# A change to a kernel

A Trainium2 kernel in raw Bass. Each change is traced through the code before it is run; then its result is given, and at the end why.

## The inputs

The reference program's inputs, by name, type and shape:

~~~text
r_dense_x: float32 [2048, 128]
ids: int32 [2048, 26]
tbl_0: float32 [12500, 128]
tbl_1: float32 [1250, 128]
tbl_2: float32 [12500, 128]
tbl_3: float32 [125000, 128]
tbl_4: float32 [12500, 128]
tbl_5: float32 [12500, 128]
tbl_6: float32 [1000, 128]
tbl_7: float32 [12500, 128]
tbl_8: float32 [1000, 128]
tbl_9: float32 [1250, 128]
tbl_10: float32 [12500, 128]
tbl_11: float32 [1000, 128]
tbl_12: float32 [1000, 128]
tbl_13: float32 [1000, 128]
tbl_14: float32 [1000, 128]
tbl_15: float32 [1250, 128]
tbl_16: float32 [1250, 128]
tbl_17: float32 [1250, 128]
tbl_18: float32 [1250, 128]
tbl_19: float32 [1250, 128]
tbl_20: float32 [1250, 128]
tbl_21: float32 [1000, 128]
tbl_22: float32 [1000, 128]
tbl_23: float32 [1250, 128]
tbl_24: float32 [1000, 128]
tbl_25: float32 [1000, 128]
W_top1: float32 [479, 512]
b_top1: float32 [512]
W_top2: float32 [512, 256]
b_top2: float32 [256]
W_top3: float32 [256, 1]
~~~

## The kernel

This version passes the check below. Lines that stand in the diff are not repeated here, as marked.

~~~python
from contextlib import ExitStack
import numpy as np
import concourse.bass as bass
from concourse import mybir
from concourse.alu_op_type import AluOpType as ALU
ACT = mybir.ActivationFunctionType
F32 = mybir.dt.float32
F32R = mybir.dt.float32r
I32 = mybir.dt.int32
P = 128
B = 2048
# ... lines 12 to 20 stand in the diff
GATHERED = [f for f in range(F) if f not in ONE_HOT]
NO, NG = len(ONE_HOT), len(GATHERED)
# ... lines 23 to 28 stand in the diff
GROUP = 4
# ... lines 30 to 55 stand in the diff
        def sb(name, shape, dt=F32):
            return ctx.enter_context(nc.sbuf_tensor(name, shape, dt))
        def pb(name, shape):
            return ctx.enter_context(nc.psum_tensor(name, shape, F32))
        def sem(name):
# ... lines 61 to 70 stand in the diff
        warm = sb("warm", [P, 1])
        ident = sb("ident", [P, P])
        lower = sb("lower", [P, PK, PK])
        zs = sb("zs", [P, GS, Q])
        packed = [sb(f"packed{t}", [P, PK, NF]) for t in range(CT)]
        zt = sb("zt", [P, NZ + 1, CS])
        h1 = sb("h1", [P, T1, CS])
        h2 = sb("h2", [P, T2, CS])
        w1 = sb("w1", [P, NZ + 1, H1])
        w2 = sb("w2", [P, T1, H2])
        cols = sb("cols", [P, T1 + T2 + T2])
        y = sb("y", [P, TILES])
        stage = [b[:, a:a + n, :].rearrange("p a s -> p (a s)").rearrange("p (k d) -> p k d", k=KT)
# ... lines 84 to 97 stand in the diff
        s_raw = [sem(f"s_raw{j}") for j in range(NO)]
        s_w = sem("s_w")
        s_cols = sem("s_cols")
        s_out = sem("s_out")
        s_ident = sem("s_ident")
        s_const = sem("s_const")
        s_own = sem("s_own")
        s_high = sem("s_high")
        s_low = sem("s_low")
        s_unit = sem("s_unit")
        s_unit_used = sem("s_unit_used")
        s_tr = sem("s_tr")
        s_lk = sem("s_lk")
        s_turned = sem("s_turned")
        s_xdense = sem("s_xdense")
        s_gpart = sem("s_gpart")
        s_zero = sem("s_zero")
        s_zs = sem("s_zs")
        s_pack1 = sem("s_pack1")
        s_packed = sem("s_packed")
        s_ztps = sem("s_ztps")
# ... lines 119 to 193 stand in the diff
        @block.gpsimd
        def _(pool):
            def gather(n, g):
                for r in GROUPS[g]:
                    pool.indirect_dma_start(
                        rows[n % ROW_BUFS][:, r, :], None, t_[f"tbl_{GATHERED[r]}"],
                        bass.IndirectOffsetOnAxis(ap=gather_ids[:, n, r:r + 1], axis=0)
                    ).then_inc(s_rows[n % ROW_BUFS][g], 16)
            pool.iota(own_i[:, :], pattern=[[1, KT]], base=0, channel_multiplier=KT).then_inc(s_const, 1)
            pool.memset(ident[:, :], 0.0).then_inc(s_ident, 1)
            pool.memset(lower[:, :, :], 1.0).then_inc(s_const, 1)
            pool.wait_ge(s_ident, 1)
            pool.affine_select(out=ident[:, :], in_=ident[:, :], compare_op=ALU.not_equal, fill=1.0,
                               base=0, pattern=[[-1, P]], channel_multiplier=1).then_inc(s_ident, 1)
            pool.wait_ge(s_const, 2)
# ... lines 209 to 303 stand in the diff
                               ps_zt[0:ZT[-1][1], FULL * P:(FULL + 1) * P]).then_inc(s_zt, 1)
            def relu1(m, j):
                act.wait_ge(s_mlp, m * MLP_USES + j + 1)
                nc.scalar.activation(h1[:, j, :], mlp_bank(j)[:, 0:CS], ACT.Relu, bias=cols[:, j:j + 1]
                                     ).then_inc(s_act, 1)
            def relu2(m, j):
                act.wait_ge(s_mlp, m * MLP_USES + T1 + j + 1)
                nc.scalar.activation(h2[:, j, :], mlp_bank(T1 + j)[:, 0:CS], ACT.Relu,
                                     bias=cols[:, T1 + j:T1 + j + 1]).then_inc(s_act, 1)
            def keep_y(m):
                act.wait_ge(s_mlp, m * MLP_USES + MLP_USES)
                nc.scalar.copy(y[:, m * CT:(m + 1) * CT], mlp_bank(T1 + T2)[:, 0:CT]).then_inc(s_act, 1)
            def last_relu1(t, j):
                act.wait_ge(s_mlp, last(t) + j + 1)
                nc.scalar.activation(h1[:, j, t * P:(t + 1) * P], last1_bank(t, j), ACT.Relu, bias=cols[:, j:j + 1]
                                     ).then_inc(s_act, 1)
            def last_relu2(t, j):
                act.wait_ge(s_mlp, last(t) + T1 + j + 1)
                nc.scalar.activation(h2[:, j, t * P:(t + 1) * P], last2_bank(t, j), ACT.Relu,
# ... lines 323 to 401 stand in the diff
                for k in range(KT):
                    pe.wait_ge(s_unit, k + 1)
# ... lines 404 to 465 stand in the diff
                    pe.wait_ge(s_zt, m * CT + CT)
                    pe.wait_ge(s_densez, m * 16 + 16)
                if j >= 2:
                    pe.wait_ge(s_act, m * MLP_USES + j - 1)
                elif j == 0 and m > 0:
                    pe.wait_ge(s_act, m * MLP_USES)
                for k in range(NZ + 1):
                    r = ZT[k][1] if k < NZ else D
                    i = nc.tensor.matmul(mlp_bank(j)[:, 0:CS], w1[0:r, k, j * P:(j + 1) * P], zt[0:r, k, :],
                                         start=(k == 0), stop=(k == NZ))
                i.then_inc(s_mlp, 1)
            def layer2(m, j):
                pe.wait_ge(s_act, m * MLP_USES + T1)
                for k in range(T1):
                    i = nc.tensor.matmul(mlp_bank(T1 + j)[:, 0:CS], w2[:, k, j * P:(j + 1) * P], h1[:, k, :],
                                         start=(k == 0), stop=(k == T1 - 1))
                i.then_inc(s_mlp, 1)
            def layer3(m):
                pe.wait_ge(s_act, m * MLP_USES + T1 + T2)
                for t in range(CT):
                    for k in range(T2):
                        i = nc.tensor.matmul(mlp_bank(T1 + T2)[:, t:t + 1], h2[:, k, t * P:(t + 1) * P],
                                             cols[:, T1 + T2 + k:T1 + T2 + k + 1], start=(k == 0), stop=(k == T2 - 1))
# ... lines 489 to 496 stand in the diff
                    pe.wait_ge(s_act, last(t) + 1)
                for k in range(NZ + 1):
                    r = ZT[k][1] if k < NZ else D
                    i = nc.tensor.matmul(last1_bank(t, j), w1[0:r, k, j * P:(j + 1) * P], zt[0:r, k, t * P:(t + 1) * P],
                                         start=(k == 0), stop=(k == NZ))
                i.then_inc(s_mlp, 1)
            def last2(t, j):
                pe.wait_ge(s_act, last(t) + T1)
                for k in range(T1):
                    i = nc.tensor.matmul(last2_bank(t, j), w2[:, k, j * P:(j + 1) * P], h1[:, k, t * P:(t + 1) * P],
                                         start=(k == 0), stop=(k == T1 - 1))
                i.then_inc(s_mlp, 1)
            def last3():
                for t in range(CT):
                    pe.wait_ge(s_act, last(t + 1))
                    for k in range(T2):
                        i = nc.tensor.matmul(last3_bank()[:, t:t + 1], h2[:, k, t * P:(t + 1) * P],
                                             cols[:, T1 + T2 + k:T1 + T2 + k + 1], start=(k == 0), stop=(k == T2 - 1))
# ... lines 515 to 595 stand in the diff
                last2(1, j)
            last3()
def pair_row(a, b):
    f, g = min(a, b), max(a, b)
    return f * NF - f * (f + 1) // 2 + (g - f - 1)
def kernel(**inputs):
    import concourse.bacc as bacc
    from concourse.bass_utils import run_bass_kernel_spmd
    nc = bacc.Bacc("TRN2", target_bir_lowering=False, num_devices=1)
    x = {name: np.ascontiguousarray(a) for name, a in inputs.items()}
    slots = [(i, k) if i < k else (NF - 1 - i, NF - k) for k in range(1, PK + 1) for i in range(NF)]
    perm = [pair_row(ORDER[f], ORDER[g]) for f, g in slots] + list(range(PAIRS, PAIRS + D))
    arrays = {name: x[name] for name in ["W_top2"] + [f"tbl_{f}" for f in GATHERED]}
    for f in ONE_HOT:
        arrays[f"tbl_{f}"] = np.concatenate([x[f"tbl_{f}"], np.zeros((KT * P - ROWS, D), np.float32)])
    arrays["w1"] = x["W_top1"][perm]
    arrays["cols"] = np.ascontiguousarray(np.concatenate(
        [x["b_top1"].reshape(T1, P), x["b_top2"].reshape(T2, P), x["W_top3"].reshape(T2, P)]).T)
# ... lines 614 to 621 stand in the diff
    build(nc, t_, out)
    r = run_bass_kernel_spmd(nc, [{f"in_{n}": a for n, a in arrays.items()}], core_ids=[0])
    return r.results[0]["out_y"]
~~~

## The check

Each version is built for the chip and then run in the instruction-level simulator with its race detector on. The run must end, and the outputs must be finite and agree with the reference within bounds. A version can fail by a data race, a semaphore race, a deadlock, NaN or inf, wrong values, a read of memory that it has not written, or a refusal by the build. The simulator fills memory that was never written with NaN and refuses most reads of bytes that still belong to an earlier tile.

## Change 1, to the kernel above

~~~diff
--- before.py
+++ after.py
@@ -12,9 +12,6 @@
 D = 128
 F = 26
 TILES = B // P
-CT = 2
-CHUNKS = TILES // CT
-CS = CT * P
 Q = 32
 QUADS = P // Q
 ONE_HOT = [6, 8, 11, 12, 13, 14, 21, 22, 24, 25]
@@ -23,6 +20,14 @@
 ROWS = 1000
 KT = 8
 assert ROWS <= KT * P
+WIDE = (2, 4, 4, 4, 2)
+CHUNKS = len(WIDE)
+FROM = [sum(WIDE[:k]) for k in range(CHUNKS + 1)]
+XT = max(WIDE)
+assert FROM[-1] == TILES
+N = XT * P
+STEPS = [(k, i) for k in range(CHUNKS) for i in range(NO * WIDE[k] // XT)]
+STEP0 = [STEPS.index((k, 0)) for k in range(CHUNKS)] + [len(STEPS)]
 DENSE = 26
 ORDER = GATHERED + [DENSE] + ONE_HOT
 NF = F + 1
@@ -30,26 +35,40 @@
 GROUPS = [list(range(g, min(g + GROUP, NG))) for g in range(0, NG, GROUP)]
 NGR = len(GROUPS)
 GS = NF - 1
-ROW_BUFS = 3
+ROW_BUFS = 2
 PK = (NF - 1) // 2
 PAIRS = PK * NF
 ZT = [(s, min(P, PAIRS - s)) for s in range(0, PAIRS, P)]
 NZ = len(ZT)
 FULL = sum(n == P for _, n in ZT)
+CT = 2
+CS = CT * P
+MLPS = TILES // CT
 H1, H2 = 512, 256
 T1, T2 = H1 // P, H2 // P
 MLP_USES = T1 + T2 + 1
-LP = NO // 2
+assert PAIRS == NF * (NF - 1) // 2 and NO % 2 == 0
+RING = KT
+USE = 2
 LB = 3
-RING = 8
-UNITS = LP * KT
-USE = 2
-assert PAIRS == NF * (NF - 1) // 2 and NO % 2 == 0 and RING == KT and KT % USE == 0
-CUT = (0, 4, NO)
+IDS = 4
 PARTS = 2
-LEAD = (0, 2, 8, 14, 20)
 SPLIT = list(range(2, NO)) + [0, 1]
-LAST = (CHUNKS - 1) * MLP_USES
+LAST = (MLPS - 1) * MLP_USES
+def released():
+    use, half = "use", "half"
+    r = [(use, 0), (use, 2), (use, 8), (use, 14), (use, 20), (half, 1), (use, 28)]
+    for k in range(1, CHUNKS):
+        a, e = FROM[k], STEP0[k]
+        per = KT // USE
+        if k > 1:
+            r.append((half, (a - 1) * PARTS + 1))
+        r.append((use, (e + 4) * per))
+        if k + 1 < CHUNKS:
+            r += [(use, (e + 6) * per), (use, (e + 8) * per), (use, (e + 10) * per), (half, (a + 1) * PARTS + 1),
+                  (half, (a + 2) * PARTS + 1), (half, (a + 2) * PARTS + 2)]
+    assert len(r) == TILES * 2
+    return r
 def build(nc, t_, out):
     ctx = ExitStack()
     with ctx:
@@ -61,10 +80,10 @@
             return ctx.enter_context(nc.semaphore(name))
         gather_ids = sb("gather_ids", [P, TILES, NG], I32)
         rows = [sb(f"rows{b}", [P, NG, D]) for b in range(ROW_BUFS)]
-        xt = sb("xt", [P, CS, NF])
+        xt = sb("xt", [P, N, NF])
         dense_x = sb("dense_x", [P, CS])
-        ids = [sb(f"ids{h}", [P, CUT[h + 1] - CUT[h], CS], I32) for h in range(2)]
-        onehot = sb("onehot", [P, RING, 2, CS], F32R)
+        ids = [sb(f"ids{b}", [P, N], I32) for b in range(IDS)]
+        onehot = sb("onehot", [P, RING, N], F32R)
         table = sb("table", [P, NO, 2, KT, D], F32R)
         own_i = sb("own_i", [P, KT], I32)
         own = sb("own", [P, KT])
@@ -84,14 +103,13 @@
                  for b, a, n in ((h1, 0, T1), (zt, 0, NZ + 1), (w1, 0, 2), (w1, 2, 2), (w2, 0, T1))]
         RAWS = len(stage) - 2
         raw = [stage[j] if j < 2 else stage[2 + (j - 2) % RAWS] for j in range(NO)]
-        ps_lk = [pb(f"ps_lk{i}", [P, 2, CS]) for i in range(LB)]
-        ps_tr = pb("ps_tr", [P, 512])
+        ps_lk = [pb(f"ps_lk{i}", [P, N]) for i in range(LB)]
+        ps_tr = pb("ps_tr", [P, GROUP * P])
         ps_gram = pb("ps_gram", [P, Q, Q])
         ps_mlp = pb("ps_mlp", [P, 512])
         ps_zt = pb("ps_zt", [P, 512])
         s_gids = sem("s_gids")
-        s_ids = [sem(f"s_ids{h}") for h in range(2)]
-        s_ids_a = sem("s_ids_a")
+        s_ids = [sem(f"s_ids{b}") for b in range(IDS)]
         s_densex = sem("s_densex")
         s_densez = sem("s_densez")
         s_rows = [[sem(f"s_rows{b}_{g}") for g in range(NGR)] for b in range(ROW_BUFS)]
@@ -119,75 +137,86 @@
         s_zt = sem("s_zt")
         s_mlp = sem("s_mlp")
         s_act = sem("s_act")
-        s_carrier = {e: sem(f"s_carrier_{e}") for e in ("dve", "pool", "sp")}
-        def bank(c, i):
-            return ps_lk[(c * LP + i) % LB]
+        s_carrier = {e: sem(f"s_carrier_{e}") for e in ("dve", "sp")}
+        def chunk_of(n):
+            return max(k for k in range(CHUNKS) if FROM[k] <= n)
+        def slot(n):
+            a = (n - FROM[chunk_of(n)]) * P
+            return slice(a, a + P)
         def mlp_bank(n):
             return (ps_mlp, ps_zt)[n % 2]
         def last(t):
             return LAST + t * (T1 + T2)
         def last1_bank(t, j):
-            return ps_lk[j][:, 0, 0:P] if j < LB else (ps_lk[0][:, 1, 0:P], ps_mlp[:, 0:P])[t]
+            return ps_lk[j][:, 0:P] if j < LB else (ps_lk[0][:, CS:CS + P], ps_mlp[:, 0:P])[t]
         def last2_bank(t, j):
-            return ((ps_mlp, ps_zt)[j][:, 0:P], ps_lk[j][:, 1, 0:P])[t]
+            return ((ps_mlp, ps_zt)[j][:, 0:P], ps_lk[j][:, CS:CS + P])[t]
         def last3_bank():
-            return ps_lk[2][:, 0, :]
+            return ps_lk[2][:, 0:CT]
         block = ctx.enter_context(nc.Block())
         @block.sync
         def _(sp):
-            def load_first_ids():
-                sp.dma_start(ids[0][:, 0:2, :].rearrange("p a s -> p (a s)"),
-                             t_["ids_onehot"][0:1, 0:2 * CS].to_broadcast([P, 2 * CS])).then_inc(s_ids_a, 16)
-                sp.dma_start(ids[0][:, 2:CUT[1], :].rearrange("p a s -> p (a s)"),
-                             t_["ids_onehot"][0:1, 2 * CS:CUT[1] * CS].to_broadcast([P, (CUT[1] - 2) * CS])
-                             ).then_inc(s_ids[0], 16)
-            def load_ids(c, h):
-                if c > 0:
-                    sp.wait_ge(s_unit, (c - 1) * UNITS + CUT[h + 1] // 2 * KT)
+            def load_ids(e):
+                if e >= IDS:
+                    sp.wait_ge(s_unit, (e - IDS + 1) * KT)
                     sp.sem_inc(s_carrier["sp"], 1)
-                sp.dma_start(ids[h][:, :, :].rearrange("p a s -> p (a s)"),
-                             t_["ids_onehot"][c:c + 1, CUT[h] * CS:CUT[h + 1] * CS].to_broadcast(
-                                 [P, (CUT[h + 1] - CUT[h]) * CS])
-                             ).then_inc(s_ids[h], 16)
-            def load_dense_x(c):
-                if c > 0:
-                    sp.wait_ge(s_xdense, c)
+                sp.dma_start(ids[e % IDS][:, :], t_["ids_onehot"][e:e + 1, :].to_broadcast([P, N])
+                             ).then_inc(s_ids[e % IDS], 16)
+            def load_dense_x(m):
+                if m > 0:
+                    sp.wait_ge(s_xdense, m)
                     sp.sem_inc(s_carrier["sp"], 1)
-                sp.dma_start(dense_x[:, :], t_["dense"][:, c * CS:(c + 1) * CS]).then_inc(s_densex, 16)
-            def load_dense_z(c):
-                if c > 0:
-                    sp.wait_ge(s_mlp, (c - 1) * MLP_USES + T1)
+                sp.dma_start(dense_x[:, :], t_["dense"][:, m * CS:(m + 1) * CS]).then_inc(s_densex, 16)
+            def load_dense_z(m):
+                if m > 0:
+                    sp.wait_ge(s_mlp, (m - 1) * MLP_USES + T1)
                     sp.sem_inc(s_carrier["sp"], 1)
-                sp.dma_start(zt[:, NZ, :], t_["dense"][:, c * CS:(c + 1) * CS]).then_inc(s_densez, 16)
+                sp.dma_start(zt[:, NZ, :], t_["dense"][:, m * CS:(m + 1) * CS]).then_inc(s_densez, 16)
             def load_raw(j):
                 if j >= 2 + RAWS:
                     sp.wait_ge(s_low, j - RAWS - 2 + 1)
                 sp.dma_start(raw[j][:, :, :], t_[f"tbl_{ONE_HOT[j]}"].rearrange("(p k) d -> p k d", k=KT)
                              ).then_inc(s_raw[j], 16)
             sp.dma_start(gather_ids[:, :, :], t_["ids_gather"].rearrange("p (t f) -> p t f", t=TILES)).then_inc(s_gids, 16)
-            load_first_ids()
-            for j in range(4):
-                load_raw(j)
-            load_ids(0, 1)
-            for j in range(4, NO):
+            load_ids(0)
+            load_raw(0)
+            load_raw(1)
+            load_ids(1)
+            load_raw(2)
+            load_raw(3)
+            load_ids(2)
+            load_raw(4)
+            load_ids(3)
+            for j in range(5, NO):
                 load_raw(j)
             load_dense_x(0)
-            for h in range(2):
-                load_ids(1, h)
+            load_ids(4)
+            load_ids(5)
             sp.dma_start(cols[:, :], t_["cols"]).then_inc(s_cols, 16)
+            load_ids(6)
+            load_ids(7)
             sp.wait_ge(s_low, NO)
+            sp.sem_inc(s_carrier["sp"], 1)
             load_dense_z(0)
             sp.dma_start(w1[:, 0:FULL, :], t_["w1"][0:FULL * P, :].rearrange("(k p) n -> p k n", p=P)).then_inc(s_w, 16)
             sp.dma_start(w1[0:ZT[-1][1], FULL, :], t_["w1"][FULL * P:PAIRS, :]).then_inc(s_w, 16)
             sp.dma_start(w1[:, NZ, :], t_["w1"][PAIRS:PAIRS + D, :]).then_inc(s_w, 16)
             sp.dma_start(w2[:, :, :], t_["W_top2"].rearrange("(k p) n -> p k n", p=P)).then_inc(s_w, 16)
             load_dense_x(1)
-            for c in range(1, CHUNKS):
-                if c + 1 < CHUNKS:
-                    for h in range(2):
-                        load_ids(c + 1, h)
-                    load_dense_x(c + 1)
-                load_dense_z(c)
+            load_ids(8)
+            for k in range(1, CHUNKS - 1):
+                e, m = STEP0[k], FROM[k] // CT
+                for i in range(4, 14):
+                    load_ids(e + i)
+                    if i == 5:
+                        load_dense_x(m + 1)
+                    elif i == 9:
+                        load_dense_x(m + 2)
+                    elif i == 10:
+                        load_dense_z(m)
+                load_dense_z(m + 1)
+            load_ids(STEP0[-1] - 1)
+            load_dense_z(MLPS - 1)
             sp.wait_ge(s_act, LAST + CT * (T1 + T2) + 1)
             sp.dma_start(out.rearrange("(p t) o -> p (t o)", t=TILES), y[:, :]).then_inc(s_out, 16)
             sp.wait_ge(s_out, 16)
@@ -209,95 +238,102 @@
             pool.affine_select(out=lower[:, :, :], in_=lower[:, :, :], compare_op=ALU.is_gt, fill=0.0,
                                base=1, pattern=[[1, PK], [-1, PK]], channel_multiplier=0).then_inc(s_const, 1)
             pool.wait_ge(s_gids, 16)
-            for n in range(TILES):
-                for h in range(2):
-                    b = n * PARTS + h
-                    if 0 < b < len(LEAD):
-                        pool.wait_ge(s_unit_used, LEAD[b])
-                    elif b >= len(LEAD):
-                        pool.wait_ge(s_gpart, max(b - 2 * PARTS, 0) + 1)
-                    gather(n, 2 * h)
-                    gather(n, 2 * h + 1)
+            for b, (what, count) in enumerate(released()):
+                if count > 0:
+                    pool.wait_ge(s_unit_used if what == "use" else s_gpart, count)
+                gather(b // 2, 2 * (b % 2))
+                gather(b // 2, 2 * (b % 2) + 1)
         @block.vector
         def _(dve):
-            def make_units(c, lo, hi):
-                for u in range(lo, hi):
-                    i, k = divmod(u, KT)
-                    h = 0 if 2 * i < CUT[1] else 1
-                    if k == 0 and c == 0 and i < 2:
-                        dve.wait_ge((s_ids_a, s_ids[0])[i], 16)
-                    elif k == 0 and 2 * i in CUT:
-                        dve.wait_ge(s_ids[h], c * 16 + 16)
-                    if u % USE == 0 and c * UNITS + u >= RING:
-                        dve.wait_ge(s_unit_used, (c * UNITS + u - RING) // USE + 1)
-                    nc.vector.tensor_scalar(onehot[:, u % RING, :, :], ids[h][:, 2 * i - CUT[h]:2 * i + 2 - CUT[h], :],
-                                            own[:, k:k + 1], None, ALU.is_equal).then_inc(s_unit, 1)
-            def pack(c, t):
-                dve.wait_ge(s_gpart, (c * CT + t + 1) * PARTS)
-                if c * CT + t > 0:
-                    dve.wait_ge(s_packed, c * CT + t)
+            def make_units(e):
+                dve.wait_ge(s_ids[e % IDS], (e // IDS + 1) * 16)
+                for k in range(KT):
+                    if k % USE == 0 and e > 0:
+                        dve.wait_ge(s_unit_used, ((e - 1) * KT + k) // USE + 1)
+                    nc.vector.tensor_scalar(onehot[:, k, :], ids[e % IDS][:, :], own[:, k:k + 1], None, ALU.is_equal
+                                            ).then_inc(s_unit, 1)
+            def low(n):
+                j = SPLIT[n]
+                dve.wait_ge(s_high, n + 1)
+                nc.vector.tensor_tensor(table[:, j, 1, :, :], raw[j][:, :, :],
+                                        table[:, j, 0, :, :].bitcast(F32), ALU.subtract).then_inc(s_low, 1)
+            def pack(n):
+                dve.wait_ge(s_gpart, (n + 1) * PARTS)
+                if n > 0:
+                    dve.wait_ge(s_packed, n)
                     dve.sem_inc(s_carrier["dve"], 1)
                 nc.vector.transpose(zs[:, :, :], ps_gram[:, :, 0:GS].rearrange("p s g -> p g s")).then_inc(s_zs, 1)
-                dve.wait_ge(s_zs, c * CT + t + 1)
-                if c > 0:
-                    dve.wait_ge(s_ztps, (c - 1) * CT + t + 1)
-                nc.vector.tensor_copy(packed[t][:, :, :], zs[:, GS - 1:GS - 1 - PK:-1, NF - 1::-1][:, :, 0:NF]
+                dve.wait_ge(s_zs, n + 1)
+                if n >= CT:
+                    dve.wait_ge(s_ztps, n - CT + 1)
+                nc.vector.tensor_copy(packed[n % CT][:, :, :], zs[:, GS - 1:GS - 1 - PK:-1, NF - 1::-1][:, :, 0:NF]
                                       ).then_inc(s_pack1, 1)
-                dve.wait_ge(s_pack1, c * CT + t + 1)
+                dve.wait_ge(s_pack1, n + 1)
                 dve.sem_inc(s_carrier["dve"], 1)
-                nc.vector.copy_predicated(packed[t][:, :, 0:PK], lower[:, :, :].bitcast(I32), zs[:, 0:PK, 0:PK]
+                nc.vector.copy_predicated(packed[n % CT][:, :, 0:PK], lower[:, :, :].bitcast(I32), zs[:, 0:PK, 0:PK]
                                           ).then_inc(s_packed, 1)
             nc.vector.memset(ps_gram[:, :, :], 0.0).then_inc(s_zero, 1)
             dve.wait_ge(s_const, 1)
             nc.vector.tensor_copy(own[:, :], own_i[:, :]).then_inc(s_own, 1)
             dve.wait_ge(s_own, 1)
             dve.sem_inc(s_carrier["dve"], 1)
-            def low(n):
-                j = SPLIT[n]
-                dve.wait_ge(s_high, n + 1)
-                nc.vector.tensor_tensor(table[:, j, 1, :, :], raw[j][:, :, :],
-                                        table[:, j, 0, :, :].bitcast(F32), ALU.subtract).then_inc(s_low, 1)
-            make_units(0, 0, KT)
-            for i in range(1, LP):
+            make_units(0)
+            for i in range(1, NO // 2):
                 low(2 * i - 2)
                 low(2 * i - 1)
-                make_units(0, i * KT, (i + 1) * KT)
+                make_units(i)
             low(NO - 2)
             low(NO - 1)
             dve.wait_ge(s_const, 3)
-            make_units(1, 0, 2 * KT)
-            pack(0, 0)
-            make_units(1, 2 * KT, 4 * KT)
-            pack(0, 1)
-            for c in range(1, CHUNKS - 1):
-                make_units(c, 4 * KT, UNITS)
-                make_units(c + 1, 0, 2 * KT)
-                pack(c, 0)
-                make_units(c + 1, 2 * KT, 4 * KT)
-                pack(c, 1)
-            make_units(CHUNKS - 1, 4 * KT, UNITS)
-            for t in range(CT):
-                pack(CHUNKS - 1, t)
+            dve.sem_inc(s_carrier["dve"], 1)
+            e = STEP0[1]
+            make_units(e)
+            pack(0)
+            make_units(e + 1)
+            make_units(e + 2)
+            pack(1)
+            for k in range(1, CHUNKS - 1):
+                a, e, f = FROM[k], STEP0[k], STEP0[k + 1]
+                for i in range(e + 3, f + 1):
+                    make_units(i)
+                pack(a)
+                pack(a + 1)
+                make_units(f + 1)
+                make_units(f + 2)
+                pack(a + 2)
+                make_units(f + 3)
+                pack(a + 3)
+                if k + 2 < CHUNKS:
+                    make_units(f + 4)
+                    make_units(f + 5)
+            make_units(STEP0[-1] - 1)
+            pack(TILES - 2)
+            pack(TILES - 1)
         @block.scalar
         def _(act):
             def high(n):
                 j = SPLIT[n]
                 act.wait_ge(s_raw[j], 16)
                 nc.scalar.copy(table[:, j, 0, :, :], raw[j][:, :, :]).then_inc(s_high, 1)
-            def evac_pair(c, i):
-                act.wait_ge(s_unit_used, (c * UNITS + (i + 1) * KT) // USE)
-                nc.scalar.copy(xt[:, :, NG + 1 + 2 * i:NG + 3 + 2 * i].rearrange("p s f -> p f s"), bank(c, i)[:, :, :]
-                               ).then_inc(s_lk, 1)
-            def evac_dense(c):
-                act.wait_ge(s_densex, (c + 1) * 16)
-                nc.scalar.copy(xt[:, :, NG], dense_x[:, :]).then_inc(s_xdense, 1)
-            def evac_group(c, t, g):
-                act.wait_ge(s_tr, (c * CT + t) * NGR + g + 1)
-                n, a = len(GROUPS[g]), GROUPS[g][0]
-                nc.scalar.copy(xt[:, t * P:(t + 1) * P, a:a + n].rearrange("p s f -> p f s"),
-                               ps_tr[:, 0:n * P].rearrange("p (f s) -> p f s", f=n)).then_inc(s_turned, 1)
-            def evac_zt(c, t):
-                act.wait_ge(s_ztps, c * CT + t + 1)
+            def evac(e):
+                k, i = STEPS[e]
+                act.wait_ge(s_unit_used, (e + 1) * KT // USE)
+                if WIDE[k] == XT:
+                    nc.scalar.copy(xt[:, :, NG + 1 + i], ps_lk[e % LB][:, :]).then_inc(s_lk, 1)
+                else:
+                    nc.scalar.copy(xt[:, 0:CS, NG + 1 + 2 * i:NG + 3 + 2 * i].rearrange("p s f -> p f s"),
+                                   ps_lk[e % LB][:, :].rearrange("p (f s) -> p f s", f=2)).then_inc(s_lk, 1)
+            def evac_dense(m):
+                act.wait_ge(s_densex, (m + 1) * 16)
+                nc.scalar.copy(xt[:, slot(m * CT).start:slot(m * CT + 1).stop, NG], dense_x[:, :]).then_inc(s_xdense, 1)
+            def evac_group(n, g):
+                act.wait_ge(s_tr, n * NGR + g + 1)
+                w, a = len(GROUPS[g]), GROUPS[g][0]
+                nc.scalar.copy(xt[:, slot(n), a:a + w].rearrange("p s f -> p f s"),
+                               ps_tr[:, 0:w * P].rearrange("p (f s) -> p f s", f=w)).then_inc(s_turned, 1)
+            def evac_zt(n):
+                t = n % CT
+                act.wait_ge(s_ztps, n + 1)
                 nc.scalar.copy(zt[:, 0:FULL, t * P:(t + 1) * P],
                                ps_zt[:, 0:FULL * P].rearrange("p (k s) -> p k s", k=FULL))
                 nc.scalar.copy(zt[0:ZT[-1][1], FULL, t * P:(t + 1) * P],
@@ -323,79 +359,118 @@
                                      bias=cols[:, T1 + j:T1 + j + 1]).then_inc(s_act, 1)
             act.wait_ge(s_own, 1)
             nc.scalar.activation(warm[:, :], own[:, 0:1], ACT.Identity)
-            for n in range(2):
+            for n in range(3):
                 high(n)
-            high(2)
-            for i in range(LP):
-                evac_pair(0, i)
+            for i in range(NO // 2):
+                evac(i)
                 if i < NGR:
-                    evac_group(0, 0, i)
-                if i < LP - 2:
+                    evac_group(0, i)
+                if i < NO // 2 - 2:
                     high(2 * i + 3)
                     high(2 * i + 4)
-                elif i == LP - 2:
+                elif i == NO // 2 - 2:
                     high(NO - 1)
                     evac_dense(0)
-            evac_group(0, 1, 0)
-            evac_group(0, 1, 1)
-            evac_group(0, 1, 2)
-            evac_group(0, 1, 3)
+            for g in range(NGR):
+                evac_group(1, g)
             act.wait_ge(s_cols, 16)
-            for c in range(1, CHUNKS):
-                act.wait_ge(s_gpart, c * CT * PARTS)
-                evac_pair(c, 0)
-                evac_zt(c - 1, 0)
-                evac_group(c, 0, 0 if c == 1 else 3)
-                evac_pair(c, 1)
-                if c > 1:
-                    keep_y(c - 2)
-                evac_dense(c)
-                evac_zt(c - 1, 1)
-                evac_pair(c, 2)
-                if c == 1:
-                    evac_group(c, 0, 1)
-                evac_pair(c, 3)
-                evac_pair(c, 4)
-                if c == 1:
-                    evac_group(c, 0, 2)
-                relu1(c - 1, 0)
-                if c == 1:
-                    evac_group(c, 0, 3)
-                evac_group(c, 1, 0)
-                relu1(c - 1, 1)
-                evac_group(c, 1, 1)
-                relu1(c - 1, 2)
-                if c == CHUNKS - 1:
-                    break
-                evac_group(c, 1, 2)
-                relu1(c - 1, 3)
-                evac_group(c, 1, 3)
-                relu2(c - 1, 0)
-                if c + 1 < CHUNKS:
-                    evac_group(c + 1, 0, 0)
-                    evac_group(c + 1, 0, 1)
-                relu2(c - 1, 1)
-                if c + 1 < CHUNKS:
-                    evac_group(c + 1, 0, 2)
-            c = CHUNKS - 1
-            relu1(c - 1, 3)
-            relu2(c - 1, 0)
-            relu2(c - 1, 1)
-            evac_zt(c, 0)
-            keep_y(c - 1)
+            for k in range(1, CHUNKS - 1):
+                a, e, m = FROM[k], STEP0[k], FROM[k] // CT
+                act.wait_ge(s_gpart, a * PARTS)
+                evac(e)
+                if k > 1:
+                    evac_group(a, 2)
+                evac_zt(a - 2)
+                evac(e + 1)
+                if m > 1:
+                    keep_y(m - 2)
+                evac_dense(m)
+                evac(e + 2)
+                if k > 1:
+                    evac_group(a, 3)
+                evac_zt(a - 1)
+                evac(e + 3)
+                if k == 1:
+                    evac_group(a, 0)
+                    evac_group(a, 1)
+                evac(e + 4)
+                if k == 1:
+                    evac_group(a, 2)
+                    evac_group(a, 3)
+                relu1(m - 1, 0)
+                evac_dense(m + 1)
+                evac(e + 5)
+                if k > 1:
+                    evac_group(a + 1, 0)
+                relu1(m - 1, 1)
+                evac(e + 6)
+                evac_group(a + 1, 0 if k == 1 else 1)
+                evac(e + 7)
+                if k == 1:
+                    evac_group(a + 1, 1)
+                relu1(m - 1, 2)
+                evac(e + 8)
+                evac_group(a + 1, 2)
+                evac(e + 9)
+                evac_group(a + 1, 3)
+                relu1(m - 1, 3)
+                relu2(m - 1, 0)
+                evac_group(a + 2, 0)
+                relu2(m - 1, 1)
+                evac_group(a + 2, 1)
+                evac_zt(a)
+                evac_zt(a + 1)
+                evac_group(a + 2, 2)
+                keep_y(m - 1)
+                relu1(m, 0)
+                evac_group(a + 2, 3)
+                relu1(m, 1)
+                relu1(m, 2)
+                evac_group(a + 3, 0)
+                relu1(m, 3)
+                evac_group(a + 3, 1)
+                evac_group(a + 3, 2)
+                relu2(m, 0)
+                evac_group(a + 3, 3)
+                relu2(m, 1)
+                evac_group(a + 4, 0)
+                evac_group(a + 4, 1)
+            a, e, m = TILES - 2, STEP0[-2], MLPS - 1
+            act.wait_ge(s_gpart, a * PARTS)
+            evac(e)
+            evac_group(a, 2)
+            evac_zt(a - 2)
+            evac(e + 1)
+            keep_y(m - 2)
+            evac_dense(m)
+            evac(e + 2)
+            evac_group(a, 3)
+            evac_zt(a - 1)
+            evac(e + 3)
+            evac(e + 4)
+            relu1(m - 1, 0)
+            evac_group(a + 1, 0)
+            relu1(m - 1, 1)
+            evac_group(a + 1, 1)
+            relu1(m - 1, 2)
+            relu1(m - 1, 3)
+            relu2(m - 1, 0)
+            relu2(m - 1, 1)
+            evac_zt(a)
+            keep_y(m - 1)
             for j in range(T1):
                 last_relu1(0, j)
-            evac_group(c, 1, 2)
-            evac_group(c, 1, 3)
+            evac_group(a + 1, 2)
+            evac_group(a + 1, 3)
             for j in range(T2):
                 last_relu2(0, j)
-            evac_zt(c, 1)
+            evac_zt(a + 1)
             for j in range(T1):
                 last_relu1(1, j)
             for j in range(T2):
                 last_relu2(1, j)
             act.wait_ge(s_mlp, LAST + CT * (T1 + T2) + 1)
-            nc.scalar.copy(y[:, c * CT:TILES], last3_bank()[:, 0:CT]).then_inc(s_act, 1)
+            nc.scalar.copy(y[:, m * CT:TILES], last3_bank()).then_inc(s_act, 1)
         @block.tensor
         def _(pe):
             def lookup_first():
@@ -404,62 +479,69 @@
                     for j in range(2):
                         if k == 0:
                             pe.wait_ge(s_raw[j], 16)
-                        m = nc.tensor.matmul(bank(0, 0)[:, j, :], raw[j][:, k, :], onehot[:, k, j, :].bitcast(F32),
+                        m = nc.tensor.matmul(ps_lk[0][:, j * CS:(j + 1) * CS], raw[j][:, k, :],
+                                             onehot[:, k, j * CS:(j + 1) * CS].bitcast(F32),
                                              start=(k == 0 and j == 0), stop=(k == KT - 1), skip_group_check=True)
                     if k % USE == USE - 1:
                         m.then_inc(s_unit_used, 1)
-            def lookup(c, i):
-                if c * LP + i >= LB:
-                    pe.wait_ge(s_lk, c * LP + i - LB + 1)
-                if c * LP + i <= LP:
+            def lookup(e):
+                c, i = STEPS[e]
+                if e >= LB:
+                    pe.wait_ge(s_lk, e - LB + 1)
+                if e <= STEP0[1]:
                     pe.wait_ge(s_low, 2 * i if i > 0 else NO)
                 for k in range(KT):
-                    u = i * KT + k
                     if c == 0:
-                        pe.wait_ge(s_unit, u + 1)
+                        pe.wait_ge(s_unit, e * KT + k + 1)
                     elif k % (KT // 2) == 0:
-                        pe.wait_ge(s_unit, c * UNITS + u + KT // 2)
-                    for j in range(2):
+                        pe.wait_ge(s_unit, e * KT + k + KT // 2)
+                    if WIDE[c] == XT:
                         for part in range(2):
-                            m = nc.tensor.matmul(bank(c, i)[:, j, :], table[:, 2 * i + j, part, k, :],
-                                                 onehot[:, u % RING, j, :], start=(k == 0 and j == 0 and part == 0),
-                                                 stop=(k == KT - 1 and part == 1), skip_group_check=True)
+                            m = nc.tensor.matmul(ps_lk[e % LB][:, :], table[:, i, part, k, :], onehot[:, k, :],
+                                                 start=(k == 0 and part == 0), stop=(k == KT - 1 and part == 1))
+                    else:
+                        for j in range(2):
+                            for part in range(2):
+                                m = nc.tensor.matmul(ps_lk[e % LB][:, j * CS:(j + 1) * CS], table[:, 2 * i + j, part, k, :],
+                                                     onehot[:, k, j * CS:(j + 1) * CS],
+                                                     start=(k == 0 and j == 0 and part == 0),
+                                                     stop=(k == KT - 1 and part == 1), skip_group_check=True)
                     if k % USE == USE - 1:
                         m.then_inc(s_unit_used, 1)
-            def turn(c, t, g):
-                n = c * CT + t
+            def turn(n, g):
                 if n * NGR + g > 0:
                     pe.wait_ge(s_turned, n * NGR + g)
                 pe.wait_ge(s_rows[n % ROW_BUFS][g], (n // ROW_BUFS + 1) * (16 * len(GROUPS[g])))
                 for k, r in enumerate(GROUPS[g]):
                     i = nc.tensor.transpose(ps_tr[:, k * P:(k + 1) * P], rows[n % ROW_BUFS][:, r, :], ident[:, :])
                 i.then_inc(s_tr, 1)
-            def gram(c, t, part):
+            def gram(n, part):
                 if part == 0:
-                    pe.wait_ge(s_lk, (c + 1) * LP)
-                    pe.wait_ge(s_turned, (c * CT + t + 1) * NGR)
-                    pe.wait_ge(s_xdense, c + 1)
-                    if c * CT + t > 0:
-                        pe.wait_ge(s_zs, c * CT + t)
+                    pe.wait_ge(s_lk, STEP0[chunk_of(n) + 1])
+                    pe.wait_ge(s_turned, (n + 1) * NGR)
+                    pe.wait_ge(s_xdense, n // CT + 1)
+                    if n > 0:
+                        pe.wait_ge(s_zs, n)
                     else:
                         pe.wait_ge(s_zero, 1)
                 for s in range(part * (Q // PARTS), (part + 1) * (Q // PARTS)):
                     for q in range(QUADS):
-                        x = t * P + q * Q + s
+                        x = slot(n).start + q * Q + s
                         i = nc.tensor.matmul(ps_gram[q * Q:q * Q + GS, s, 0:GS], xt[:, x, 0:GS],
                                              xt[:, x, 1:NF], start=True, stop=True)
                 i.then_inc(s_gpart, 1)
-            def turn_pairs(c, t):
-                pe.wait_ge(s_packed, c * CT + t + 1)
+            def turn_pairs(n):
+                m, t = divmod(n, CT)
+                pe.wait_ge(s_packed, n + 1)
                 if t > 0:
-                    pe.wait_ge(s_zt, c * CT + t)
-                    if c == CHUNKS - 1:
+                    pe.wait_ge(s_zt, n)
+                    if m == MLPS - 1:
                         pe.wait_ge(s_act, last(1))
-                elif c > 0:
-                    pe.wait_ge(s_act, (c - 1) * MLP_USES + T1 + T2)
+                elif m > 0:
+                    pe.wait_ge(s_act, (m - 1) * MLP_USES + T1 + T2)
                 flat = packed[t][:, :, :].rearrange("p k i -> p (k i)")
-                for k, (a, n) in enumerate(ZT):
-                    i = nc.tensor.transpose(ps_zt[0:n, k * P:(k + 1) * P], flat[:, a:a + n], ident[:, :])
+                for k, (a, w) in enumerate(ZT):
+                    i = nc.tensor.transpose(ps_zt[0:w, k * P:(k + 1) * P], flat[:, a:a + w], ident[:, :])
                 i.then_inc(s_ztps, 1)
             def layer1(m, j):
                 if j == 0:
@@ -489,8 +571,8 @@
                 i.then_inc(s_mlp, 1)
             def last1(t, j):
                 if j == 0:
-                    pe.wait_ge(s_zt, (CHUNKS - 1) * CT + t + 1)
-                    pe.wait_ge(s_densez, CHUNKS * 16)
+                    pe.wait_ge(s_zt, (MLPS - 1) * CT + t + 1)
+                    pe.wait_ge(s_densez, MLPS * 16)
                     if t > 0:
                         pe.wait_ge(s_act, last(t))
                 elif t == 0 and j == LB:
@@ -515,81 +597,120 @@
                 i.then_inc(s_mlp, 1)
             pe.wait_ge(s_ident, 2)
             lookup_first()
-            turn(0, 0, 0)
-            for i in range(1, LP):
-                lookup(0, i)
+            turn(0, 0)
+            for i in range(1, NO // 2):
+                lookup(i)
                 if i < NGR:
-                    turn(0, 0, i)
-            gram(0, 0, 0)
-            lookup(1, 0)
-            gram(0, 0, 1)
-            turn(0, 1, 0)
-            turn(0, 1, 1)
-            lookup(1, 1)
-            turn(0, 1, 2)
-            lookup(1, 2)
-            turn(0, 1, 3)
-            gram(0, 1, 0)
-            gram(0, 1, 1)
-            for c in range(1, CHUNKS):
-                turn_pairs(c - 1, 0)
-                if c == 1:
-                    turn(c, 0, 0)
-                else:
-                    turn(c, 0, 3)
-                    layer3(c - 2)
-                lookup(c, 3)
-                turn_pairs(c - 1, 1)
-                if c == 1:
-                    turn(c, 0, 1)
-                lookup(c, 4)
-                if c == 1:
-                    turn(c, 0, 2)
+                    turn(0, i)
+            e = STEP0[1]
+            gram(0, 0)
+            lookup(e)
+            gram(0, 1)
+            turn(1, 0)
+            turn(1, 1)
+            lookup(e + 1)
+            turn(1, 2)
+            lookup(e + 2)
+            turn(1, 3)
+            gram(1, 0)
+            gram(1, 1)
+            for k in range(1, CHUNKS - 1):
+                a, e, f, m = FROM[k], STEP0[k], STEP0[k + 1], FROM[k] // CT
+                if k > 1:
+                    turn(a, 2)
+                turn_pairs(a - 2)
+                if m > 1:
+                    layer3(m - 2)
+                lookup(e + 3)
+                if k > 1:
+                    turn(a, 3)
+                turn_pairs(a - 1)
+                if k == 1:
+                    turn(a, 0)
+                    turn(a, 1)
+                lookup(e + 4)
+                if k == 1:
+                    turn(a, 2)
+                    turn(a, 3)
                     pe.wait_ge(s_cols, 16)
                     pe.wait_ge(s_w, 16 * 4)
-                layer1(c - 1, 0)
-                if c == 1:
-                    turn(c, 0, 3)
-                gram(c, 0, 0)
-                if c + 1 < CHUNKS:
-                    lookup(c + 1, 0)
-                turn(c, 1, 0)
-                layer1(c - 1, 1)
-                turn(c, 1, 1)
-                layer1(c - 1, 2)
-                gram(c, 0, 1)
-                if c == CHUNKS - 1:
-                    break
-                turn(c, 1, 2)
-                layer1(c - 1, 3)
-                turn(c, 1, 3)
-                if c + 1 < CHUNKS:
-                    lookup(c + 1, 1)
-                layer2(c - 1, 0)
-                gram(c, 1, 0)
-                if c + 1 < CHUNKS:
-                    turn(c + 1, 0, 0)
-                    lookup(c + 1, 2)
-                    turn(c + 1, 0, 1)
-                layer2(c - 1, 1)
-                if c + 1 < CHUNKS:
-                    turn(c + 1, 0, 2)
-                gram(c, 1, 1)
-            c = CHUNKS - 1
-            layer1(c - 1, 3)
-            layer2(c - 1, 0)
-            layer2(c - 1, 1)
-            turn_pairs(c, 0)
-            layer3(c - 1)
+                layer1(m - 1, 0)
+                lookup(e + 5)
+                if k > 1:
+                    turn(a + 1, 0)
+                layer1(m - 1, 1)
+                lookup(e + 6)
+                turn(a + 1, 0 if k == 1 else 1)
+                lookup(e + 7)
+                if k == 1:
+                    turn(a + 1, 1)
+                layer1(m - 1, 2)
+                lookup(e + 8)
+                turn(a + 1, 2)
+                lookup(e + 9)
+                turn(a + 1, 3)
+                layer1(m - 1, 3)
+                gram(a, 0)
+                layer2(m - 1, 0)
+                turn(a + 2, 0)
+                gram(a, 1)
+                layer2(m - 1, 1)
+                turn(a + 2, 1)
+                gram(a + 1, 0)
+                turn_pairs(a)
+                gram(a + 1, 1)
+                lookup(f)
+                turn_pairs(a + 1)
+                turn(a + 2, 2)
+                layer3(m - 1)
+                layer1(m, 0)
+                turn(a + 2, 3)
+                layer1(m, 1)
+                gram(a + 2, 0)
+                lookup(f + 1)
+                layer1(m, 2)
+                turn(a + 3, 0)
+                gram(a + 2, 1)
+                layer1(m, 3)
+                turn(a + 3, 1)
+                lookup(f + 2)
+                turn(a + 3, 2)
+                layer2(m, 0)
+                turn(a + 3, 3)
+                layer2(m, 1)
+                turn(a + 4, 0)
+                gram(a + 3, 0)
+                turn(a + 4, 1)
+                gram(a + 3, 1)
+            a, e, m = TILES - 2, STEP0[-2], MLPS - 1
+            turn(a, 2)
+            turn_pairs(a - 2)
+            layer3(m - 2)
+            lookup(e + 3)
+            turn(a, 3)
+            turn_pairs(a - 1)
+            lookup(e + 4)
+            layer1(m - 1, 0)
+            gram(a, 0)
+            turn(a + 1, 0)
+            layer1(m - 1, 1)
+            turn(a + 1, 1)
+            layer1(m - 1, 2)
+            gram(a, 1)
+            layer1(m - 1, 3)
+            layer2(m - 1, 0)
+            layer2(m - 1, 1)
+            turn_pairs(a)
+            layer3(m - 1)
             for j in range(T1):
                 last1(0, j)
-            turn(c, 1, 2)
-            turn(c, 1, 3)
+            turn(a + 1, 2)
+            turn(a + 1, 3)
             for j in range(T2):
                 last2(0, j)
-            gram(c, 1, 0)
-            gram(c, 1, 1)
-            turn_pairs(c, 1)
+            gram(a + 1, 0)
+            gram(a + 1, 1)
+            turn_pairs(a + 1)
             for j in range(T1):
                 last1(1, j)
             for j in range(T2):
@@ -614,8 +735,8 @@
     ids = x["ids"].reshape(P, TILES, F)
     arrays["dense"] = np.ascontiguousarray(x["r_dense_x"].reshape(P, TILES, D).transpose(2, 1, 0)).reshape(D, B)
     arrays["ids_gather"] = np.ascontiguousarray(ids[:, :, GATHERED]).reshape(P, TILES * NG)
-    arrays["ids_onehot"] = np.ascontiguousarray(
-        ids[:, :, ONE_HOT].reshape(P, CHUNKS, CT, NO).transpose(1, 3, 2, 0)).reshape(CHUNKS, NO * CS)
+    arrays["ids_onehot"] = np.concatenate(
+        [np.ascontiguousarray(ids[:, FROM[k]:FROM[k + 1], ONE_HOT].transpose(2, 1, 0)).reshape(-1, N) for k in range(CHUNKS)])
     t_ = {n: nc.dram_tensor(f"in_{n}", a.shape, mybir.dt.from_np(a.dtype), kind="ExternalInput").ap()
           for n, a in arrays.items()}
     out = nc.dram_tensor("out_y", (B, 1), F32, kind="ExternalOutput").ap()
~~~

### Trace

**Step 1. Inventory, in diff order.**
- Constants: `WIDE = (2, 4, 4, 4, 2)`, `CHUNKS` 5, `FROM` [0, 2, 6, 10, 14, 16], `N` 512. `STEPS` has 5+10+10+10+5 = 40 entries, `STEP0` [0, 5, 15, 25, 35, 40]. `ROW_BUFS` 2, `MLPS` 8, new `released()`.
- SBUF: `xt` [P,512,27], four `ids` buffers, `onehot` [P,8,512].
- PSUM: `ps_lk` three banks of [P,512]. `s_ids` becomes four semaphores.
- sync: new `load_ids` schedule, `load_dense_x/z` per two tiles.
- gpsimd: gathers wait by `released()`.
- vector: `make_units(e)` per step, `pack(n)` per tile, new order.
- scalar: `evac(e)` and a new order.
- tensor: `lookup(e)`, `turn(n, g)`, `gram(n, part)`, a new order.
- host: `ids_onehot` becomes rows of 512.

**Step 2. Space.** Bytes per partition: gather_ids 1024, rows 16384, xt 55296, dense_x 1024, ids 8192, onehot 16384, table 81920, own_i, own and warm 68, ident 512, lower 676, zs 3328, packed 2808, zt 4096, h1 4096, h2 2048, w1 8192, w2 4096, cols 32, y 64. The sum is 210240, against about 208 KiB, the usable amount in the Trainium skill's SBUF page. About 2.6 KB stays free, enough for small padding. PSUM: 3 + 1 + 2 (`ps_gram`, 4 KiB) + 1 + 1 = 8 banks. Both fit.

**Step 3. Host layout.** Chunk 0 transposes to (10, 2, 128), so it gives 5 rows, each with two features of 256. Chunk 1 gives (10, 4, 128), 10 rows of one feature each. Total is 40 rows, equal to the steps. `evac` splits narrow steps with `f=2` and takes wide steps whole. The layouts agree.

**Step 4. Row buffers.** Could a gather overwrite rows still to be turned? Each lookup adds 4 to `s_unit_used`. The `released()` counts are use 0, 2, 8, 14, 20, half 1, use 28, then use 36, 44, 52, 60, half 7, 9, 10, then half 11, use 76, and so on: 7+7+8+8+2 = 32 entries.
- b=4 (tile 2, groups 0 and 1) waits use 20, the end of `lookup(4)`, after `turn(0,1)`.
- b=6 waits 28, the end of `lookup(6)`, after `turn(1,1)`.
- b=11 waits half 7, `gram(3,0)`, after `turn(3,3)`.
- b=15 waits use 76, within `lookup(18)`, after `turn(5,3)`.
- b=31 waits 156, within `lookup(38)`, after `turn(13,3)`.

Matmuls complete in program order, so each count covers the earlier turns. Every gather is also released before the turn that needs it.

**Step 5. Index buffers, first pass.** `load_ids(e)` waits `s_unit >= (e - IDS + 1) * KT`. For e=4 that is 8, the units of step 0, the previous user of `ids[0]`. For e=22 it is 152, which means steps 0 to 18 made once each. This rests on every step being made exactly once and in order. `make_units(e)` waits `s_ids[e % IDS]` for `(e // IDS + 1) * 16`, which matches.

**Step 6. The one-hot ring.** Slot k is rewritten in step e after `s_unit_used >= ((e - 1) * KT + k) // USE + 1`. For e=1, k=0 that is 1: units 0 and 1 of step 0 consumed. For e=20, k=6 it is 79+1 = 80, the end of `lookup(19)`. The formula protects only against step e-1, so it too needs steps in rising order.

**Step 7. The vector order.** Does each step appear once? The prologue makes 0 to 4, then 5, 6, 7. The loop begins `for i in range(e + 3, f + 1)`.
- k=1 (e=5, f=15): 8 to 15, pack 2 and 3, then 16, 17, pack 4, 18, pack 5. Since `k + 2 < CHUNKS` is 3 < 5, `make_units(f + 4)` and `make_units(f + 5)` make 19 and 20.
- k=2 (e=15, f=25): `range(18, 26)` makes 18, 19, 20 again, then 21 to 25, and later 26 to 30.
- k=3 (e=25, f=35): `range(28, 36)` makes 28, 29, 30 again.

So the queue holds 18, 19, 20, 18, 19, 20, 21. Steps 18 to 20 and 28 to 30 are each made twice.

**Step 8. Is the second step 18 held back by something?** Its waits ask `s_unit_used` for ((17)*8+0)//2+1 = 69 up to 72. The first `make_units(20)` already waited for 80, so these pass at once. The instruction writes `onehot[:, 0, :]`. The tensor queue's `lookup(20)` reads that slot after `s_unit` 164, from the first step 20. Nothing makes the vector engine wait for `lookup(20)`: its first count is 81, and no duplicate of steps 18 to 20 asks for more than 80. Thus the DVE write and PE read of slot 0 are unordered on every schedule.

The duplicate also reads `ids[2]`. `load_ids(22)` writes that buffer once `s_unit` reaches 152, which the first step 18 supplied. The duplicate's `s_ids[2] >= 80` was already true, so it does not separate this read from the DMA either.

**Step 9. Is that place reached?** A hang before it would be met first.
- SP: `load_dense_z(2)`, before `load_ids(19)`, waits `s_mlp` 11. `layer1(1,3)` gives it, ahead of `lookup(17)` on PE.
- `load_ids(20)` waits 136, already met.
- First step 19 waits use 76, from `lookup(18)`. That needs `turn(6,2)`, `turn_pairs(4)` and `layer3(1)`. Packs 4 and 5 precede step 19 on the vector queue.
- First step 20 waits use 80, from `lookup(19)`, whose `s_lk` 17 comes from `evac(16)`. ACT reaches that after `s_gpart` 12, and `gram(5,1)` is already behind PE.
- Earlier, `lookup(8)` needs `s_lk` 6, given by `evac(5)` after `gram(1,1)`. `gram(2,0)` needs `s_lk` 15, `s_turned` 12 and `s_xdense` 2, all issued before ACT's `relu2(0,0)`. `turn_pairs(2)` needs `s_act` 6, which `relu2(0,1)` gives.

No cycle appears ahead of step 18's repeat.

**Step 10. Remaining places.** `xt` slots: `evac(5)` follows `s_gpart >= 4`. `evac_group(6,0)` follows `turn(6,0)`, issued after `gram(4,1)`, so tile 2's columns are free. Wide lookups write 512 fp32, exactly one bank, with one `start`. Narrow ones set `start` only for j=0, so the j=1 columns find clear bits. `ps_zt` is rewritten by `turn_pairs(2)` only after `s_act` 6. These hold.

**Step 11. Weighing.** The repeated steps also raise `s_unit` by 24 too many, so later lookups and index loads would pass early and take wrong one-hots. Wrong values would follow, but only after the first unordered access. The overlap of the second `make_units(18)` with `lookup(20)` on `onehot`, or with `load_ids(22)` on `ids[2]`, is met first and holds for every schedule. The forecast is a data race report.

Verdict before the run: it fails with a data race (chance of passing: 4 in 100).

### Result

The version failed with a data race.

~~~text
RaceCondition: Single-core race (core 0)
READ(ids2) without proper synchronization with prior op WRITE(ids2) that updates s_ids2 to 96, but this READ only waited on s_ids2 >= 80. The prior op is SDMA packets on HWDGE queue of SP (qSPDynamicHW) engines 0,1,2,3,4,5,6,7,8,9,10,11,12,13,14,15 (#46 on engine 0).
Prior Instruction I-155 :  SP DMACopy out=[dt.int32@ids2_set:[[512, 128], [1, 512]]] in=[dt.int32@in_ids_onehot_set+11264:[[0, 128], [1, 512]]] queue=qSPDynamicHW mode=Copy oob_is_err=True cce_op=AluOpType.bypass single_packet=False ant_dge_precooked=True  update:S[s_ids2]+=16
Current Instruction I-1401 : DVE TensorScalarPtr wait:S[s_unit_used]>=69 out=[dt.float32r@onehot_set:[[4096, 128], [1, 512]]] in=[dt.int32@ids2_set:[[512, 128], [1, 512]], dt.float32@own_set:[[8, 128], [1, 1]]] op0=AluOpType.is_equal reverse0=False op1=AluOpType.bypass reverse1=False apply_transpose=False is_tensor_scalar_addr=False is_scalar_tensor_tensor=False is_tensor_tensor_scan=False negate_second_output=False  update:S[s_unit]++1
~~~

## Trying a fix

Steps 7 and 8 found it: I-1401, DVE waiting `s_unit_used>=69`, is the repeated `make_units(18)`; offset 11264 is row 22, whose DMA raises `s_ids2` to 96 against the awaited 80. For k > 1 the range must start at `e + 6`, mending 28 to 30 as well.

~~~diff
--- before.py
+++ after.py
@@ -295,5 +295,5 @@
             for k in range(1, CHUNKS - 1):
                 a, e, f = FROM[k], STEP0[k], STEP0[k + 1]
-                for i in range(e + 3, f + 1):
+                for i in range(e + (3 if k == 1 else 6), f + 1):
                     make_units(i)
                 pack(a)
~~~

The vector queue now makes 8 to 20, 21 to 30, 31 to 38 and then 39, so all 40 steps occur once and in order, and `s_unit` ends at 320. No space changes. The packs keep their places, and the waits of `lookup`, `load_ids` and `gram` appear to be met ahead of them. The risk is a later hang or race in the long new orders, which the early stop hid. Chance of passing: 88 in 100.

The patched version passed the check.

The pass confirms that the one start value cures the repeats in both later trips, and no race or hang lay behind them in the simulator; the patched version was not run on a chip. It adds no wait and gives up no part of the change. "the range must start at `e + 6`" holds only while the trip before ends with `make_units(f + 5)`. No other printed place repeats a step.

## Why change 1 failed

The rule is in the code: both release counts, `s_unit` for `ids` and `s_unit_used` for `onehot`, name a step by its position, so they protect a buffer only if each step is made once and in order. Before the change each trip made the last `KT` units of its own chunk and stopped at `4 * KT` of the next, where the following trip began.

A chip would be harmed (not run): the duplicate rewrites one-hot slots that `lookup(20)` may be reading, and surplus `s_unit` counts release later waits early.

The trace in hindsight. The forecast of the trace was right. Step 7 decided it by listing the vector order, and step 8 named both the 69 and the `ids[2]` read against `load_ids(22)`.

Step 9: "`load_ids(20)` waits 136, already met" holds. Steps 0 to 16 make 17 * 8 = 136 units, and `lookup(16)` waits for 136 on the tensor queue ahead of `layer1(1,3)`, which gives the `s_mlp` 11 that `load_dense_z(2)` waited for.

Step 11: "raise `s_unit` by 24 too many" is false for the whole run: 24 after steps 18 to 20, 48 after 28 to 30.

The runs settle that the build accepts the space and that I-1401 is reached. The `onehot` overlap with `lookup(20)` was not reported, since the run stopped at the `ids2` read; the patched version lacks it, since no step repeats.

To carry over. When a software pipeline's loop is re-split so that one trip prepares steps for the next, write out the produced step numbers across two trips; a release count that is computed from a step's number assumes that each step up to it is made exactly once and in order.
